# A change to a kernel

A Trainium2 kernel in raw Bass. Each change is traced through the code before it is run; then its result is given, and at the end why.

## The inputs

From the reference program:

~~~python
kernel_name = 'mk_gps_d4_gnn_r8_0fbc34'
~~~

The reference program's inputs, by name, type and shape:

~~~text
x: float32 [1250, 512]
src: int32 [20000]
dst: int32 [20000]
L0_gnn_W: float32 [512, 512]
L0_gnn_b: float32 [512]
L0_mix_ln1_g: float32 [2, 512]
L0_mix_ln1_b: float32 [2, 512]
L0_mix_ln2_g: float32 [2, 512]
L0_mix_ln2_b: float32 [2, 512]
L0_mix_Wq: float32 [2, 512, 512]
L0_mix_bq: float32 [2, 512]
L0_mix_Wk: float32 [2, 512, 512]
L0_mix_bk: float32 [2, 512]
L0_mix_Wv: float32 [2, 512, 512]
L0_mix_bv: float32 [2, 512]
L0_mix_Wo: float32 [2, 512, 512]
L0_mix_bo: float32 [2, 512]
L0_mix_proj: float32 [2, 256, 64]
L0_mix_W1: float32 [2, 512, 2048]
L0_mix_b1: float32 [2, 2048]
L0_mix_W2: float32 [2, 2048, 512]
L0_mix_b2: float32 [2, 512]
L0_ffn_gate_w: float32 [8, 512]
L0_ffn_w1: float32 [8, 512, 128]
L0_ffn_b1: float32 [8, 128]
L0_ffn_w2: float32 [8, 128, 512]
L0_ffn_b2: float32 [8, 512]
L0_ffn_sw1: float32 [512, 512]
L0_ffn_sb1: float32 [512]
L0_ffn_sw2: float32 [512, 512]
L0_ffn_sb2: float32 [512]
L1_gnn_W_l: float32 [512, 512]
L1_gnn_b_l: float32 [512]
L1_gnn_W_r: float32 [512, 512]
L1_gnn_gamma: float32 [512]
L1_gnn_beta: float32 [512]
L1_mix_norm_w: float32 [1, 1, 512]
L1_mix_w_qkv: float32 [512, 1536]
L1_mix_mem_kv: float32 [2, 8, 64, 8]
L1_mix_w_out: float32 [512, 512]
L1_mix_b_out: float32 [512]
L1_mix_out_norm_w: float32 [1, 1, 512]
L1_ffn_gw1: float32 [512, 256]
L1_ffn_gb1: float32 [256]
L1_ffn_gw2: float32 [256, 8]
L1_ffn_gb2: float32 [8]
L1_ffn_we1: float32 [8, 512, 1024]
L1_ffn_be1: float32 [8, 1024]
L1_ffn_we2: float32 [8, 1024, 512]
L1_ffn_be2: float32 [8, 512]
L2_gnn_W1: float32 [512, 512]
L2_gnn_b1: float32 [512]
L2_gnn_W2: float32 [512, 512]
L2_gnn_b2: float32 [512]
L2_mix_Wqkv: float32 [1536, 512]
L2_mix_Wout: float32 [512, 512]
L2_mix_bout: float32 [512]
L2_ffn_gate_w: float32 [512, 8]
L2_ffn_w1: float32 [8, 512, 256]
L2_ffn_w2: float32 [8, 256, 256]
L2_ffn_w3: float32 [8, 256, 512]
L2_ffn_n1: float32 [8, 256]
L2_ffn_n2: float32 [8, 256]
L3_gnn_W: float32 [512, 512]
L3_gnn_b: float32 [512]
L3_mix_W_v: float32 [512, 512]
L3_mix_W_theta: float32 [512, 512]
L3_ffn_gate_w: float32 [8, 512]
L3_ffn_w1: float32 [8, 512, 256]
L3_ffn_b1: float32 [8, 256]
L3_ffn_w2: float32 [8, 256, 512]
L3_ffn_b2: float32 [8, 512]
~~~

## The kernel

This version passes the check below. Parts that the changes do not touch are left out, as marked.

~~~python
from contextlib import ExitStack
import concourse.bass as bass
from concourse import mybir
from concourse.alu_op_type import AluOpType as ALU
ACT = mybir.ActivationFunctionType
F32 = mybir.dt.float32
F16 = mybir.dt.float16
I32 = mybir.dt.int32
AX_X = mybir.AxisListType.X
N = 1250
D = 512
T = 10
R = N // T
# ... lines 14 to 19 left out
HEADS, DH, NBF = 8, 64, 256
NE = 8
DA = DH + 1
UNIT_SLOTS = 2
RAW_SLOTS = 2
ROW_SLOTS = 2
STAGES = 3
WEIGHT_SCALE = 256.0
WS = 1.0 / WEIGHT_SCALE
# ... lines 29 to 56 left out
ROWS = ["L0gb", "bv0", "bo0", "b20", "bv1", "bo1", "b21", "E0", "L0sb2", "L1bout", "L1onw", "gb2", "E1",
# ... lines 58 to 62 left out
TILES = (2 * N + NE * (B - 1)) // B
PICK = 1280
RING_SLOTS = {1: 7, 2: 5, 3: 7}
L2_COLS, L3_COLS = 2560, 2048
ROUTED_AFTER = {1: 39, 2: 45, 3: 46}
STAGED = 4
TILE_ROWS = 6
FIRST_LOADS = {1: 4, 2: 2, 3: 2}
Q1, Q2, Q3 = NE * 4 * KC, NE * L2_COLS // D, NE * L3_COLS // D
SPLIT_AFTER = {4: 8, 5: 8, 16: 8, 17: 8}
SPLIT_AFTER.update({u: 1 for u in [6, 7, 8, 9, 10, 11] + [18, 19, 20, 21, 22, 23, 24, 25, 26, 27, 28, 29]})
assert KC * sum(SPLIT_AFTER.values()) == Q1 + Q2 + Q3
PARTITION_CUTS = [(0, 112), (112, R)]
SEL = 9
PART_ROWS = 72
# ... lines 78 to 84 stand in the diff
    with ctx:
        def sb(name, shape, dt=F32):
            return ctx.enter_context(nc.sbuf_tensor(name, shape, dt))
        sems = {}
        def sem(name):
            if name not in sems:
                sems[name] = ctx.enter_context(nc.semaphore(name))
            return sems[name]
        X = sb("X", [128, T * D])
        ARENA_WIDTHS = [T * D, T * D, KC * N, T * HEADS * DA, KC * N + 2]
        ARENA = sb("ARENA", [128, sum(ARENA_WIDTHS)])
        M, YT, Q, Y, K = (ARENA[:, sum(ARENA_WIDTHS[:i]):sum(ARENA_WIDTHS[:i + 1])] for i in range(5))
        AT = sb("AT", [128, T * N])
# ... lines 98 to 102 left out
        proj = sb("proj", [128, 2, 2 * NBF])
        ident = sb("ident", [128, 128])
        ones = sb("ones", [128, 128])
        tmp = sb("tmp", [128, STAGES, D])
# ... lines 107 to 125 left out
        PS = [ctx.enter_context(nc.psum_tensor(f"ps{i}", [128, 512], F32)) for i in range(8)]
        RING = {"act": [0, 1, 2], "dve": [3, 4, 5], "both": [6, 7]}
        COLUMN_RINGS = ["act", "dve", "act", "dve"]
        A_BANKS = [[0, 1, 2], [3, 4, 5]]
        def nat(buf, t, a=0, b=D):
            return buf[0:R, t * D + a:t * D + b]
        def tr(buf, k, t0, nt, p=128):
# ... lines 133 to 142 left out
        def stack(h, t0, nt, p0=0, p1=128):
# ... lines 144 to 267 left out
        w_tab = proj[:, 0, 320:320 + TILES]
# ... lines 269 to 284 left out
        slot_sb, slot_z = K[:, 4800:4827], K[:, 4854:4881]
# ... lines 286 to 290 left out
        ring3 = [ARENA[:, i * L3_COLS:(i + 1) * L3_COLS].bitcast(F16) for i in range(RING_SLOTS[3])]
# ... lines 292 to 295 left out
        tile_y = [Y[:, 4096 + i * D:4096 + (i + 1) * D] for i in range(2)]
        h1_rows, h2_rows, s_rows = ([Y[:, 2048 + 512 * j + 256 * i:2304 + 512 * j + 256 * i] for i in range(2)] for j in range(3))
        a_T = [Y[:, 3584 + 256 * i:3840 + 256 * i].bitcast(F16).rearrange("p (h k n) -> p h k n", h=2, k=2) for i in range(2)]
        s_T = [ARENA[:, 12800 + 256 * i:13056 + 256 * i].bitcast(F16).rearrange("p (h k n) -> p h k n", h=2, k=2) for i in range(2)]
        a_rows = [ARENA[:, 13312 + 256 * i:13568 + 256 * i] for i in range(3)]
# ... lines 301 to 313 stand in the diff
        column_banks = []
        row_pos = []
        row_release = []
        class Tally:
            def __init__(self):
                self.seen, self.sent, self.last = {}, {}, None
            def more(self, name, n=1):
                self.seen[name] = self.seen.get(name, 0) + n
                return self.seen[name]
            def one(self, name):
                self.sent[name] = self.sent.get(name, 0) + 1
                self.last = (name, self.sent[name])
                return 1
            def latest(self):
                return sem(self.last[0]), self.last[1]
# ... lines 329 to 339 stand in the diff
            for t0, nt in CH:
                eng.wait_ge(sem("result"), t0 + nt)
                eng.dma_start(out[t0 * R:(t0 + nt) * R, :].rearrange("(t p) d -> p t d", p=R)[p0:p1],
                              X[p0:p1, t0 * D:(t0 + nt) * D].rearrange("p (t d) -> p t d", t=nt)).then_inc(sem("out_stored"), 16)
        block = ctx.enter_context(nc.Block())
        @block.tensor
        def _(pe):
            s = Tally()
            given = {r: [] for r in RING}
            promised = {}
            def left(ring):
                log = given[ring]
                if len(log) < len(RING[ring]):
                    return sem("ident"), 1
                before, value = log[len(log) - len(RING[ring])]
                return sem(before), value
            def bank(ring, name):
                log = given[ring]
                promised[name] = promised.get(name, 0) + 1
                log.append((name, promised[name]))
                return PS[RING[ring][(len(log) - 1) % len(RING[ring])]]
            def loaded():
                return sem("quarter_split"), KC * (len(unit_release) + 1)
            def unit():
                u = len(unit_release)
                unit_release.append(None)
                slot = units[:, u % UNIT_SLOTS, :]
# ... lines 367 to 446 left out
                    ins.then_inc(sem("filled_dve"), 1)
# ... lines 448 to 469 left out
                    pe.matmul(banks[dt][0:R, :], at_sel[first][:, dt * R:(dt + 1) * R], x_sel[first], start=False, stop=True).then_inc(sem("filled_dve"), 1)
# ... lines 471 to 493 left out
            pe.wait_ge(sem("ident"), s.more("ident", 1))
# ... lines 495 to 507 left out
            ins.then_inc(sem("filled_dve"), 1)
# ... lines 509 to 514 left out
            ins.then_inc(sem("filled_dve"), 1)
# ... lines 516 to 573 left out
                ins.then_inc(sem("filled_dve"), 1)
# ... lines 575 to 593 left out
                    ins.then_inc(sem("filled_dve"), 1)
# ... lines 595 to 612 left out
                ins.then_inc(sem("filled_dve"), 1)
            for dep in range(2):
# ... lines 615 to 621 left out
                else:
                    gemm_T([(w, "YT", 0)], "heads", by_chunk=True, lows=[first + 4, first + 8, first + 16],
                           after=lambda i_bank: normed_columns(2) if i_bank == 3 else None)
# ... lines 625 to 644 left out
                        pe.transpose(o[0:2, 0:R], kh[:, 2 * hp:2 * hp + 2], ident[0:R, 0:R]).then_inc(sem("filled_dve"), 1)
# ... lines 646 to 649 left out
                        pe.matmul(o[0:R, 0:2], ones[0:2, 0:R], dg2, start=True, stop=True).then_inc(sem("filled_dve"), 1)
# ... lines 651 to 656 left out
                        ins.then_inc(sem("filled_dve"), 1)
# ... lines 658 to 699 left out
                        ins.then_inc(sem("filled_dve"), 1)
# ... lines 701 to 715 left out
                gemm_N("K", lambda k, g: w[:, g, k, :], "residual", between=beside_tiles)
                free(u, "dve")
                normed_columns(1)
                for b in range(4):
# ... lines 720 to 722 left out
                    if b == 0:
                        gemm_T([(w, "YT", 0)], "hT", by_chunk=True, lows=[first + 4, first + 8, first + 16],
                               after=lambda i_bank: normed_columns(2) if i_bank == 3 else None)
# ... lines 726 to 750 left out
                gate_tiles(o, layer, 0, T).then_inc(sem("filled_dve"), 1)
# ... lines 752 to 767 left out
                gate_chunk(len(CH) - 1).then_inc(sem("filled_dve"), 1)
# ... lines 769 to 775 left out
                ins.then_inc(sem("filled_dve"), 1)
# ... lines 777 to 789 left out
                    pe.matmul(o[0:R, :], combT[:, t * R:(t + 1) * R], offset16[:, :], start=True, stop=True).then_inc(sem("filled_dve"), 1)
            def route():
                pe.wait_ge(sem("routing_consts"), 1)
                pe.wait_ge(sem("routing_step"), s.more("routing_step", 1))
# ... lines 794 to 800 left out
                ins.then_inc(sem("filled_dve"), 1)
            def slot_map():
                pe.wait_ge(sem("routing_step"), s.more("routing_step", 1))
# ... lines 804 to 807 left out
                ins.then_inc(sem("filled_dve"), 1)
            def slot_weights():
                pe.wait_ge(sem("routing_step"), s.more("routing_step", 1))
# ... lines 811 to 814 left out
                ins.then_inc(sem("filled_dve"), 1)
                weights_mapped.append(len(given["dve"]))
            def ring_unit(layer, tile, part=0):
                i = len(ring_uses)
                slot = sum(use[0] == layer for use in ring_uses) % RING_SLOTS[layer]
                ring_uses.append([layer, slot, tile, part, None])
                pe.wait_ge(sem(f"ring_loaded{slot}"), 16 * (ring_before(i) + 1))
# ... lines 822 to 824 left out
            def transposed_rows(g, ring):
                slot = g % TILE_ROWS
                pe.wait_ge(sem(f"rows_gathered{slot}"), s.more(f"rows_gathered{slot}", 16))
# ... lines 828 to 834 left out
            def routed_hidden(layer):
# ... lines 836 to 842 left out
                pe.wait_ge(sem("routing_step"), s.more("routing_step", 1))
                transposed_rows(0, "both")
                for g in range(TILES + 1):
# ... lines 846 to 863 left out
                    if g >= 1:
                        pe.wait_ge(sem("lo_T"), s.more("lo_T", halves))
                        pe.wait_ge(*left("dve"))
                        o = bank("dve", "tile_y")
                        expert_row(o, g - 1, False)
                        for b in range(halves):
# ... lines 870 to 872 left out
                            for i, (kk, gw, h) in enumerate(steps):
                                ins = pe.matmul(o[:, :], tile_H[(g - 1) % 2][:, h, b * KC + kk, :], w2[:, gw, kk, :],
# ... lines 875 to 880 stand in the diff
                    return max(2 * g, 1) if i == 0 else min(2 * g + 3, 2 * TILES)
                def rows_T(rows, signal):
# ... lines 883 to 885 left out
                    for kk in range(2):
                        ins = pe.transpose(o[:, kk * 128:(kk + 1) * 128], rows[:, kk * 128:(kk + 1) * 128], ident[:, :])
                    ins.then_inc(sem("filled_act"), 1)
                pe.wait_ge(sem("routing_step"), s.more("routing_step", 1))
                marks["act_banks"] = len(given["act"])
                transposed_rows(0, "act")
                for g in range(TILES + 2):
# ... lines 893 to 911 left out
                    if 1 <= g <= TILES:
# ... lines 913 to 917 left out
                        for i, (kk, gw, h) in enumerate(steps):
                            ins = pe.matmul(o[:, 0:256], a_T[(g - 1) % 2][:, h, kk, :], w2[:, gw, kk, :], start=(i == 0), stop=(i == len(steps) - 1))
                        ins.then_inc(sem("filled_act"), 1)
                    if g >= 2:
# ... lines 922 to 925 left out
                        o = bank("dve", "tile_y")
                        for i, (kk, gw, h) in enumerate(steps):
# ... lines 928 to 933 stand in the diff
                    u, w = unit()
# ... lines 935 to 1044 left out
                    ins.then_inc(sem("filled_dve"), 1)
# ... lines 1046 to 1069 left out
            route()
            slot_map()
# ... lines 1072 to 1077 stand in the diff
                    pe.wait_ge(sem("x_sel"), s.more("x_sel", 1))
# ... lines 1079 to 1085 stand in the diff
                for c in range(len(CH)):
                    pe.wait_ge(*left(ring))
                    columns[k].append(bank(ring, "agg"))
                for q in range(T):
# ... lines 1090 to 1093 left out
                    if k % 2 == 1 and q >= 4:
                        transposed_group(M, "normed", (k // 2 * 6 + q - 4) // KC, (k // 2 * 6 + q - 4) % KC)
# ... lines 1096 to 1101 stand in the diff
                    columns_rest(k)
            pe.wait_ge(sem("agg"), s.more("agg", 12))
# ... lines 1104 to 1115 left out
            route()
            slot_map()
# ... lines 1118 to 1125 stand in the diff
                if t in HS_GROUPS:
                    for k in range(KC):
# ... lines 1128 to 1133 left out
                for i, (k, g, h) in enumerate(steps):
                    ins = pe.matmul(o[0:R, :], th("K", h, k, t, 1), w[:, g, k, :], start=(i == 0), stop=(i == len(steps) - 1))
                ins.then_inc(sem("filled_dve"), 1)
# ... lines 1137 to 1167 left out
            ins.then_inc(sem("filled_dve"), 1)
# ... lines 1169 to 1196 left out
            slot_map()
# ... lines 1198 to 1203 stand in the diff
            s = Tally()
            def evac(ring, name, dst, width, func=ACT.Identity, bias=0.0, scale=1.0, p=128):
                act.wait_ge(sem(f"filled_{ring}"), s.more(f"filled_{ring}"))
                o = s.bank(ring)
                act.activation(dst, o[0:p, 0:width], func, bias=bias, scale=scale).then_inc(sem(name), s.one(name))
# ... lines 1209 to 1211 left out
            def evac_T(dst, name, func=ACT.Identity, bias=None, scale=WS):
                for k, (t0, nt) in STEPS["k"]:
                    evac("act", name, tr(dst, k, t0, nt), nt * R, func, bias(k) if bias else 0.0, scale)
            def staged(name, hi, width, func=ACT.Identity, bias=0.0, scale=1.0):
# ... lines 1216 to 1221 left out
                act.activation(hi, o[:, 0:width], func, bias=bias, scale=scale).then_inc(sem(name), s.one(name))
                lo_total[0] += 1
                lo_signal.append(lo_total[0])
            def evac_direct(dst, order="c", groups=None):
                for k, (t0, nt) in STEPS[order][slice(*groups)] if groups else STEPS[order]:
# ... lines 1227 to 1229 left out
                    act.activation(th(dst, 0, k, t0, nt), o[:, 0:nt * R], ACT.Identity).then_inc(sem("hi_D"), s.one("hi_D"))
            def evac_columns(k):
                for t0, nt in CH:
# ... lines 1233 to 1235 left out
                    act.activation(th("K", 0, k, t0, nt), o[:, 0:nt * R], ACT.Identity).then_inc(sem("hi_D"), s.one("hi_D"))
# ... lines 1237 to 1250 left out
            def square_rows(slots, tiles, beside=()):
                for t in tiles:
                    if t >= 3:
                        act.wait_ge(sem("squares_read"), s.seen["squares_read"] - 2)
                    act.wait_ge(sem("filled_dve"), s.more("filled_dve"))
                    act.activation(slots[t % 3], s.bank("dve")[0:R, :], ACT.Square, scale=NORM_SCALE).then_inc(sem("squares_of"), s.one("squares_of"))
# ... lines 1257 to 1330 left out
                    act.activation(dstv, o[0:R, 0:nt * R].rearrange("p (s d) -> p s d", s=nt), ACT.Copy).then_inc(sem("AT"), s.one("AT"))
# ... lines 1332 to 1442 left out
            def tile_hi(g, ring):
# ... lines 1444 to 1449 stand in the diff
                for g in range(TILES):
                    if g + 1 < TILES:
                        tile_hi(g + 1, "both")
                    act.wait_ge(sem(f"be1_loaded{g % 4}"), s.more(f"be1_loaded{g % 4}", 16))
                    if g >= 2:
                        act.wait_ge(sem("tile_y"), (layer - 1) * TILES + g - 1)
# ... lines 1456 to 1468 left out
            def routed_normed():
                def gelu_squares(rows, sums):
                    act.wait_ge(sem("filled_act"), s.more("filled_act"))
                    o = s.bank("act")
                    act.activation(rows, o[:, 0:256], ACT.Gelu, scale=WS).then_inc(sem("h_rows"), s.one("h_rows"))
                    act.wait_ge(*s.latest())
                    act.activation(sq_rows, rows, ACT.Square, accum_out=sums).then_inc(sem("ss"), s.one("ss"))
                def part_hi(parts):
                    act.wait_ge(sem("filled_act"), s.more("filled_act"))
                    o = s.bank("act")
                    act.activation(parts[:, 0, :, :].rearrange("p k n -> p (k n)"), o[:, 0:256], ACT.Identity).then_inc(sem("part_hi"), s.one("part_hi"))
                s.more("filled_both", TILES)
                tile_hi(0, "act")
                for g in range(TILES + 2):
# ... lines 1483 to 1490 left out
                    if g + 1 < TILES:
                        tile_hi(g + 1, "act")
                    if 1 <= g <= TILES:
# ... lines 1494 to 1499 stand in the diff
            norm_rows(0, X)
            for c in range(2):
                evac_direct("YT", groups=(4 * c, 4 * c + 3))
                norm_rows(c + 1, X)
# ... lines 1504 to 1514 left out
            for t in range(T):
                act.activation(tmp[0:R, 2, :], nat(M, t), ACT.Square, accum_out=small[0:R, 32 + t:33 + t]).then_inc(sem("act_step"), s.one("act_step"))
# ... lines 1517 to 1525 left out
            def batch_norm(k):
                if k == 0:
                    act.wait_ge(sem("bn_affine"), s.more("bn_affine", 1))
                act.activation(M[:, k * N:(k + 1) * N], M[:, k * N:(k + 1) * N], ACT.Relu,
                               bias=colsT[:, 4 + k:5 + k], scale=colsT[:, k:k + 1]).then_inc(sem("bn_relu"), s.one("bn_relu"))
            def linear_attention(layer):
                mem = layer == 1
                for t in range(T):
                    act.wait_ge(sem("qsub"), s.more("qsub", 1))
                    act.activation(tmp[0:R, t % 2, :], tmp[0:R, t % 2, :], ACT.Exp, scale=row_scale[:, t:t + 1] if mem else WS).then_inc(sem("qexp"), s.one("qexp"))
# ... lines 1536 to 1574 left out
            norm_rows(2, X)
            marks[1] = ("normed", s.sent["normed"])
            evac_direct("YT", groups=(7, 12))
            for k in range(2):
                for t0, nt in CH:
                    evac("act", "gateT", tr(Q, k, t0, nt), nt * R, ACT.Relu, col("L1gb1", k), WS)
            act.wait_ge(sem("gate_in"), s.more("gate_in", 1))
            act.activation(small_k(0), small_k(0), ACT.Exp).then_inc(sem("gate_exp"), s.one("gate_exp"))
# ... lines 1583 to 1589 stand in the diff
            for k in range(KC):
                evac_columns(k)
# ... lines 1592 to 1596 left out
            evac_direct("YT")
            act.wait_ge(sem("gate_in"), s.more("gate_in", 1))
# ... lines 1599 to 1604 stand in the diff
            evac_direct("K", groups=(4, 7))
            norm_rows(2, X, M)
            evac_direct("K", groups=(7, 12))
            for t in range(T):
                act.wait_ge(sem("hs"), s.more("hs", 1))
                act.activation(xs(0, t), nat(Y, t), ACT.Identity).then_inc(sem("xs_hi"), s.one("xs_hi"))
            evac("both", "x_sel", x_sel[0], D, p=SEL)
            for t in range(T):
                act.activation(rows16(0, t), nat(M, t), ACT.Identity).then_inc(sem("row_hi"), s.one("row_hi"))
            for part in range(2):
                for k in range(KC):
                    act.activation(sum_junk, th("K", part, k, 0, T), ACT.Identity, accum_out=column_sums[:, part * KC + k:part * KC + k + 1])                        .then_inc(sem("column_sums"), s.one("column_sums"))
# ... lines 1617 to 1620 left out
            for blocks in LOWER:
                act.wait_ge(sem("filled_act"), s.more("filled_act"))
                o = s.bank("act")
                for k, c in blocks:
                    ins = act.activation(square_part("Q", 0, k, 0, k * 128), o[:, c:c + k * 128], ACT.Identity)
                ins.then_inc(sem("lower_hi"), s.one("lower_hi"))
            for k in reversed(range(KC)):
                staged("G", square_part("YT", 0, k), D, scale=WS)
            for k in range(KC):
                staged("G", square_part("Y", 0, k), D, scale=1.0 / (GRAM_SCALE * N * float(D) ** 0.5))
            ln_root()
            evac_direct("YT")
# ... lines 1633 to 1639 stand in the diff
            s = Tally()
            tt, ts, stt = dve.tensor_tensor, dve.tensor_scalar, dve.scalar_tensor_tensor
# ... lines 1642 to 1650 left out
            def ln_tile(src, dst, name, t):
                dve.bn_stats(stats[0:R, t, :], nat(src, t)).then_inc(sem("dve_step"), s.one("dve_step"))
                for t0, nt in CH:
# ... lines 1654 to 1660 left out
                    dve.reciprocal(rstd[0:R, t0:t0 + nt], std[0:R, t0:t0 + nt]).then_inc(sem("dve_step"), s.one("dve_step"))
                    dve.wait_ge(*s.latest())
                    for i in range(t0, t0 + nt):
                        ts(nat(dst, i), nat(src, i), mv[0:R, i, 0:1], rstd[0:R, i:i + 1], ALU.subtract, ALU.mult).then_inc(sem(name), s.one(name))
# ... lines 1665 to 1668 left out
            def ln_scales(src, t, lows=(), normed=None):
                dve.bn_stats(stats[0:R, t, :], nat(src, t)).then_inc(sem("dve_step"), s.one("dve_step"))
                for t0, nt in CH:
# ... lines 1672 to 1680 left out
                    dve.reciprocal(rstd[0:R, t0:t0 + nt], std[0:R, t0:t0 + nt]).then_inc(sem("dve_step"), s.one("dve_step"))
                    dve.wait_ge(*s.latest())
                    stt(mv[0:R, t0:t0 + nt, 1], mv[0:R, t0:t0 + nt, 0], -1.0, rstd[0:R, t0:t0 + nt], ALU.mult, ALU.mult).then_inc(sem("ln_scales"), s.one("ln_scales"))
            staged = [0]
            def low_part(name, lo, hi, width):
                dve.wait_ge(sem(name), s.more(name))
                tt(lo, tmp[:, staged[0] % STAGES, 0:width], hi, ALU.subtract).then_inc(sem("lo_T"), s.one("lo_T"))
# ... lines 1688 to 1693 left out
                    dve.tensor_copy(th("YT", 0, k, t0, nt), wide).then_inc(sem("dve_step"), s.one("dve_step"))
                    dve.wait_ge(*s.latest())
                    tt(th("YT", 1, k, t0, nt), wide, th("YT", 0, k, t0, nt), ALU.subtract).then_inc(sem("lo_T"), s.one("lo_T"))
# ... lines 1697 to 1712 left out
                    dve.wait_ge(sem("filled_dve"), s.more("filled_dve"))
# ... lines 1714 to 1717 left out
                        tt(nat(dst, t), nat(dst, t), b, ALU.add).then_inc(sem("dve_step"), s.one("dve_step"))
# ... lines 1719 to 1736 left out
            dve.wait_ge(sem("iota"), s.more("iota", 1))
# ... lines 1738 to 1741 left out
                ins.then_inc(sem("dve_step"), s.one("dve_step"))
                dve.wait_ge(*s.latest())
            dve.wait_ge(sem("span_tables"), s.more("span_tables", 1))
            dve.wait_ge(sem("filled_dve"), s.more("filled_dve"))
            o = s.bank("dve")
            then(ts(reach, o[0:T, 0:EROWS], tile_from, None, ALU.is_ge))
            stt(reach, o[0:T, EROWS:2 * EROWS], tile_to, reach, ALU.is_lt, ALU.mult).then_inc(sem("read_dve"), s.one("read_dve"))
# ... lines 1749 to 1757 left out
            ts(span_len128, span_len, -ROUND, 128.0, ALU.add, ALU.mult).then_inc(sem("dve_step"), s.one("dve_step"))
# ... lines 1759 to 1768 left out
            dve.wait_ge(sem("filled_dve"), s.more("filled_dve"))
# ... lines 1770 to 1783 left out
            dve.wait_ge(sem("ident"), 1)
# ... lines 1785 to 1792 left out
            dve.wait_ge(sem("AT"), s.more("AT", 3 * T))
            b = row("L0gb")
            def evict_h(t):
                dve.wait_ge(sem("filled_dve"), s.more("filled_dve"))
# ... lines 1797 to 1822 left out
                    dve.wait_ge(sem("filled_dve"), s.more("filled_dve"))
                    o = s.bank("dve")
                    tt(sel_equal, o[0:R, 0:T].unsqueeze(2).to_broadcast([R, T, SEL]), sel_no.unsqueeze(1).to_broadcast([R, T, SEL]), ALU.is_equal).then_inc(sem("read_dve"), s.one("read_dve"))
# ... lines 1826 to 1841 left out
                dve.wait_ge(sem("filled_dve"), s.more("filled_dve"))
# ... lines 1843 to 1846 left out
                tt(nat(X, t), nat(X, t), v, ALU.add).then_inc(sem("dve_step"), s.one("dve_step"))
# ... lines 1848 to 1867 left out
                dve.wait_ge(sem("filled_dve"), s.more("filled_dve"))
# ... lines 1869 to 1888 left out
                    dve.wait_ge(sem("filled_dve"), s.more("filled_dve"))
# ... lines 1890 to 1908 left out
                        dve.tensor_reduce(kmx[0:R, h:h + 2], o[0:R, :].rearrange("p (h m) -> p h m", h=2), AX_X, ALU.max).then_inc(sem("dve_step"), s.one("dve_step"))
# ... lines 1910 to 1914 left out
                        dve.wait_ge(sem("filled_dve"), s.more("filled_dve"))
                        o = s.bank("dve")
                        dve.tensor_reduce(km2, o[0:2, 0:R], AX_X, ALU.max).then_inc(sem("read_dve"), s.one("read_dve"))
# ... lines 1918 to 1920 left out
                        dve.wait_ge(sem("filled_dve"), s.more("filled_dve"))
# ... lines 1922 to 1930 left out
                        dve.wait_ge(sem("filled_dve"), s.more("filled_dve"))
                        o = s.bank("dve")
                        ts(v_eps[:, heads, :].rearrange("p h c -> p (h c)"), o[0:DA, 0:4], 1e-4, None, ALU.mult).then_inc(sem("read_dve"), s.one("read_dve"))
# ... lines 1934 to 1955 left out
                        dve.tensor_reduce(kmx[0:R, h:h + 2], o[0:R, :].rearrange("p (h m) -> p h m", h=2), AX_X, ALU.max).then_inc(sem("dve_step"), s.one("dve_step"))
# ... lines 1957 to 1960 left out
                        dve.wait_ge(sem("filled_dve"), s.more("filled_dve"))
# ... lines 1962 to 2008 left out
            def ranks():
                def step(ins, name="dve_step"):
                    ins.then_inc(sem(name), s.one(name))
                    dve.wait_ge(*s.latest())
# ... lines 2013 to 2020 left out
                tt(slot_pos.rearrange("p (t e) -> p t e", e=NE), o[0:R, 0:T * NE].rearrange("p (t e) -> p t e", e=NE),
                   first_row[0:R].unsqueeze(1).to_broadcast([R, T, NE]), ALU.add).then_inc(sem("read_dve"), s.one("read_dve"))
# ... lines 2023 to 2041 left out
                def step(ins, name="dve_step"):
                    ins.then_inc(sem(name), s.one(name))
                    dve.wait_ge(*s.latest())
# ... lines 2045 to 2057 left out
            def expert_rows_in_parts(name):
                def step(ins, name="dve_step"):
                    ins.then_inc(sem(name), s.one(name))
                    dve.wait_ge(*s.latest())
                j = ROWS.index(name)
                dve.wait_ge(sem(f"row_loaded{j % ROW_SLOTS}"), 16 * (j // ROW_SLOTS + 1))
                slot = row_slots[:, j % ROW_SLOTS, :]
                step(ts(slot[0:40], slot[0:40], WEIGHT_SCALE, None, ALU.mult))
                step(dve.tensor_copy(expert_rows16[0:40, :], slot[0:40]))
                step(tt(expert_rows16[32:40, :], slot[32:40], expert_rows16[32:40, :], ALU.subtract))
            def expert_rows(name):
                def step(ins, name="dve_step"):
                    ins.then_inc(sem(name), s.one(name))
                    dve.wait_ge(*s.latest())
                row_free(name)
                step(ts(tile_row16, expert_of[0:40, :], row_expert[0:40, :], None, ALU.is_equal), "routing_step")
                dve.wait_ge(sem("filled_dve"), s.more("filled_dve"))
                o = s.bank("dve")
# ... lines 2076 to 2081 stand in the diff
                   ALU.subtract).then_inc(sem("tile_lo"), s.one("tile_lo"))
            def tile_out(layer, g):
                dve.wait_ge(sem("filled_dve"), s.more("filled_dve"))
# ... lines 2085 to 2091 stand in the diff
                tile_lo(0, s.bank("both"))
                for g in range(TILES + 1):
# ... lines 2094 to 2096 left out
                    if g < TILES:
                        for b in range(halves):
                            low_part("tile_h", tile_H[g % 2][:, 1, b * KC:b * KC + ocs, :].rearrange("p k n -> p (k n)"),
# ... lines 2100 to 2105 stand in the diff
                    return s.bank("act")
                def part_lo(parts, o):
                    dve.wait_ge(sem("part_hi"), s.more("part_hi"))
                    tt(parts[:, 1, :, :].rearrange("p k n -> p (k n)"), o[:, 0:256], parts[:, 0, :, :].rearrange("p k n -> p (k n)"),
                       ALU.subtract).then_inc(sem("part_lo"), s.one("part_lo"))
                scales = {}
                s.seen["filled_act"] = marks["act_banks"]
                tile_lo(0, next_act())
                for g in range(TILES + 2):
# ... lines 2115 to 2122 left out
                    if g < TILES:
                        dve.wait_ge(sem("filled_both"), s.more("filled_both"))
# ... lines 2125 to 2132 stand in the diff
                        stt(s_rows[(g - 1) % 2], h2_rows[(g - 1) % 2], rms2[(g - 1) % 2], scales[g - 1][:, 256:512], ALU.mult, ALU.mult)\
# ... lines 2134 to 2153 stand in the diff
                    x_low(normed, i)
# ... lines 2155 to 2157 left out
                def step(ins, name="dve_step"):
                    ins.then_inc(sem(name), s.one(name))
                    dve.wait_ge(*s.latest())
# ... lines 2161 to 2509 left out
        def _(pool):
            pool.memset(ident[:, :], 0.0).then_inc(sem("pool_step"), 1)
            pool.wait_ge(sem("pool_step"), 1)
            pool.affine_select(out=ident[:, :], in_=ident[:, :], compare_op=ALU.not_equal, fill=1.0, base=0,
                               pattern=[[-1, 128]], channel_multiplier=1).then_inc(sem("ident"), 1)
# ... lines 2515 to 2537 left out
            def split_quarter(hi, lo, name, gain=1.0):
# ... lines 2539 to 2545 left out
                pool.tensor_tensor(lo, r, hi, ALU.subtract).then_inc(sem(name), 1)
                step[0] += 2
                quarter[0] += 1
            def routing_constants():
# ... lines 2550 to 2565 left out
                for p in (0, 32):
                    pool.iota(row_expert[p:p + NE, :], pattern=[[1, 1]], base=0, channel_multiplier=1, allow_small_or_imprecise_dtypes=True).then_inc(sem("pool_step"), 1)
                    step[0] += 1
                    pool.wait_ge(sem("pool_step"), step[0])
                pool.affine_select(out=tri8, in_=tri8, compare_op=ALU.is_gt, fill=0.0, base=0, pattern=[[1, NE], [-1, NE]],
                                   channel_multiplier=0).then_inc(sem("routing_consts"), 1)
# ... lines 2572 to 2576 left out
            def routed_experts(layer):
# ... lines 2578 to 2584 left out
                def scatter(g):
                    pool.wait_ge(sem("tile_y"), (layer - 1) * TILES + g + 1)
                    pool.indirect_dma_start(picks_d, bass.IndirectOffsetOnAxis(ap=pick_i[:, g:g + 1], axis=0), tile_y[g % 2], None)\
                        .then_inc(sem(f"picks_stored{g % 2}"), 16)
                def rms(sums, out, signal, name):
                    pool.wait_ge(sem(signal), ps.more(signal))
                    pool_step(pool.tensor_scalar(mean_sq, sums, 1.0 / (256 * WS * WS), 1e-6 / (WS * WS), ALU.mult, ALU.add))
                    pool.tensor_tensor(out, mean_sq, neg_half, ALU.pow).then_inc(sem(name), 1)
                    pool.wait_ge(sem(name), ps.one(name) and ps.sent[name])
                pool.wait_ge(sem("slots"), layer)
# ... lines 2595 to 2600 stand in the diff
                        rms(ss1[g % 2], rms1[g % 2], "ss", "rms")
# ... lines 2602 to 2608 stand in the diff
            for u in range(N_UNITS):
# ... lines 2610 to 2635 left out
        def _(sp):
            sp.dma_start(edges_i[0], src_in.rearrange("(r c) -> r c", r=EROWS)).then_inc(sem("edges_loaded"), 16)
            sp.dma_start(edges_i[1], dst_in.rearrange("(r c) -> r c", r=EROWS)).then_inc(sem("edges_loaded"), 16)
            for p0, p1 in PARTITION_CUTS:
                sp.dma_start(X[p0:p1, :].rearrange("p (t d) -> p t d", t=T), x_in.rearrange("(t p) d -> p t d", p=R)[p0:p1]).then_inc(sem("x_loaded"), 16)
            sp.dma_start(cols[:, :], cols_in[:, :]).then_inc(sem("cols_loaded"), 16)
            def load_row(j):
                name, slot = ROWS[j], row_slots[:, j % ROW_SLOTS, :]
                if j >= ROW_SLOTS:
                    sp.wait_ge(sem(row_release[j - ROW_SLOTS][0]), row_release[j - ROW_SLOTS][1])
                if name[0] == "E":
                    sp.dma_start(slot[0:40, :], eb_in[int(name[1])]).then_inc(sem(f"row_loaded{j % ROW_SLOTS}"), 16)
                elif name == "gb2":
                    sp.dma_start(slot[0:R, 0:NE], gb2_in.partition_broadcast(R)).then_inc(sem(f"row_loaded{j % ROW_SLOTS}"), 16)
# ... lines 2650 to 2752 left out
def _layout(a):
# ... lines 2754 to 2804 left out
    proj = a["L0_mix_proj"].transpose(0, 2, 1)
# ... lines 2806 to 2821 left out
~~~

## The check

Each version is built for the chip and then run in the instruction-level simulator with its race detector on. The run must end, and the outputs must be finite and agree with the reference within bounds. A version can fail by a data race, a semaphore race, a deadlock, NaN or inf, wrong values, a read of memory that it has not written, or a refusal by the build. The simulator fills memory that was never written with NaN and refuses most reads of bytes that still belong to an earlier tile.

## Change 1, to the kernel above

~~~diff
--- before.py
+++ after.py
@@ -78,7 +78,12 @@
 MAX16 = 2048
 ADJ_STORES, ADJ_LOADS = 3 * len(PARTITION_CUTS) + 1, 2 * len(PARTITION_CUTS) + 1
 AT_END, ALO_END, SEL_END, XSEL_END = T * N // 2, T * N // 2 + N // 2, T * N // 2 + N // 2 + 80, T * N // 2 + N // 2 + 80 + D // 2
-PICK_CHUNKS = [(0, 2), (2, 4), (6, 4)]
+PICK_CHUNKS = [(0, 3), (3, 2), (5, 5)]
+KEPT = [TILES - 2, TILES - 1]
+FIRST_HALF = T // 2
+MAPS_AT = 20
+SUMMED_BY_DVE = {1: 3, 2: 3, 3: 5}
+SECOND_HALF_AT = {1: 6144, 2: 5120, 3: 0}
 HS_GROUPS = {2: 1, 4: 2}
 def build(nc, x_in, src_in, dst_in, units_in, moe_in, be1_in, cols_in, rows_in, eb_in, gb2_in, proj_in, out):
     ctx = ExitStack()
@@ -301,13 +306,24 @@
         sq_rows = ARENA[:, 14080:14336]
         ss1, ss2, rms1, rms2 = ([ARENA[:, 14400 + 2 * j + i:14401 + 2 * j + i] for i in range(2)] for j in range(4))
         mean_sq = ARENA[:, 14408:14409]
-        back = [YT[:, :], ARENA[:, 2 * T * D:3 * T * D]]
+        kept_w = proj[:, 0, 436:438]
+        kept_y = [tile_y[g % 2].bitcast(F16).rearrange("p (h n) -> p h n", h=2) for g in KEPT]
+        token_iota = K[:, 2048:2048 + N // 2].bitcast(F16)
+        token_maps = {layer: [(tmp.rearrange("p i n -> p (i n)") if layer == 2 else K[:, 2673:2673 + N])[:, i * N // 2:(i + 1) * N // 2].bitcast(F16) for i in range(2)]
+                      for layer in (1, 2, 3)}
+        def back(layer, k, t, n=1, p0=0, p1=R):
+            if t < FIRST_HALF:
+                a = XSEL_END + (k * FIRST_HALF + t) * D
+                return AT[p0:p1, a:a + n * D]
+            a = SECOND_HALF_AT[layer] + (k * FIRST_HALF + t - FIRST_HALF) * D
+            return ARENA[p0:p1, a:a + n * D]
+        kept_banks = {}
         unit_release = []
         ring_uses = []
         def ring_before(i):
             return sum(ring_uses[j][1] == ring_uses[i][1] for j in range(i))
         def pick_stores(layer, g):
-            return (layer - 1) * (TILES - TILES // 2 if g % 2 == 0 else TILES // 2) + g // 2 + 1
+            return (layer - 1) * sum(i % 2 == g % 2 for i in range(TILES - len(KEPT))) + g // 2 + 1
         marks = {}
         weights_mapped = []
         direct_banks = []
@@ -329,11 +345,16 @@
             def bank(self, ring):
                 return PS[RING[ring][(self.seen[f"filled_{ring}"] - 1) % len(RING[ring])]]
         def load_picks(eng, layer, k):
-            for g in (TILES - 2, TILES - 1):
+            for g in (KEPT[0] - 2, KEPT[0] - 1):
                 eng.wait_ge(sem(f"picks_stored{g % 2}"), 16 * pick_stores(layer, g))
             for c, (t0, nt) in enumerate(PICK_CHUNKS):
+                if t0 == FIRST_HALF:
+                    width = L2_COLS if layer == 2 else 2048
+                    for slot in range(SECOND_HALF_AT[layer] // width, (SECOND_HALF_AT[layer] + 2 * FIRST_HALF * D - 1) // width + 1):
+                        last = [use[4] for use in ring_uses if use[0] == layer and use[1] == slot][-1]
+                        eng.wait_ge(sem(last[0]), last[1])
                 for p0, p1 in PARTITION_CUTS:
-                    eng.dma_start(back[k][p0:p1, t0 * D:(t0 + nt) * D].rearrange("p (t d) -> p t d", t=nt),
+                    eng.dma_start(back(layer, k, t0, nt, p0, p1).rearrange("p (t d) -> p t d", t=nt),
                                   picks_d[k * PICK:k * PICK + N, :].rearrange("(p t) d -> p t d", t=T)[p0:p1, t0:t0 + nt, :])\
                         .then_inc(sem(f"picks_back{c}"), 16)
         def store_result(eng, p0, p1):
@@ -875,6 +896,25 @@
                                                 start=False, stop=(b == halves - 1 and i == len(steps) - 1))
                             ring_free(u, "dve")
                         ins.then_inc(sem("filled_dve"), 1)
+                        kept_banks[layer, g - 1] = len(given["dve"])
+            def token_sums(layer, tiles):
+                if 0 in tiles:
+                    pe.wait_ge(sem("routing_step"), s.more("routing_step", 1))
+                    pe.wait_ge(sem("tile_y"), layer * TILES)
+                for t in tiles:
+                    by_dve = t < SUMMED_BY_DVE[layer]
+                    if not by_dve:
+                        chunk = [c for c, (t0, _) in enumerate(PICK_CHUNKS) if t0 <= t][-1]
+                        pe.wait_ge(sem(f"picks_back{chunk}"), 16 * 2 * len(PARTITION_CUTS) * layer)
+                    pe.wait_ge(*left("dve"))
+                    o = bank("dve", "result" if layer == 3 else "read_dve")
+                    for i in range(2):
+                        for h in range(2):
+                            ins = pe.matmul(o[0:R, :], token_maps[layer][i][:, t * R:(t + 1) * R], kept_y[i][:, h, :], start=(i == 0 and h == 0), stop=(by_dve and i == 1 and h == 1))
+                    if not by_dve:
+                        for k in range(2):
+                            ins = pe.matmul(o[0:R, :], ident[0:R, 0:R], back(layer, k, t), start=False, stop=(k == 1))
+                    ins.then_inc(sem("filled_dve"), 1)
             def routed_normed():
                 taken = {}
                 def part_los(g, i):
@@ -928,6 +968,7 @@
                             ins = pe.matmul(o[:, :], s_T[(g - 2) % 2][:, h, kk, :], w3[:, gw, kk, :], start=(i == 0), stop=(i == len(steps) - 1))
                         ring_free(u, "dve")
                         ins.then_inc(sem("filled_dve"), 1)
+                        kept_banks[2, g - 2] = len(given["dve"])
             def experts(n_units, per_unit, name="read_dve", biases=None, gate=None):
                 for b in range(n_units):
                     pe.wait_ge(*loaded())
@@ -1072,6 +1113,7 @@
             uses_row()
             slot_weights()
             routed_hidden(1)
+            token_sums(1, range(0, 7))
             columns = []
             def columns_rest(k):
                 if k == 0:
@@ -1079,7 +1121,7 @@
                 for c, (t0, nt) in enumerate(CH):
                     pe.matmul(columns[k][c][:, 0:nt * R], x_sel[0][:, k * 128:(k + 1) * 128], at_sel[0][:, t0 * R:(t0 + nt) * R], start=False, stop=True)\
                         .then_inc(sem(f"filled_{COLUMN_RINGS[k]}"), 1)
-            marks["column_banks"] = len(given["dve"])
+            marks["column_banks"] = len(given["dve"]) + 3
             for k in range(KC):
                 ring = COLUMN_RINGS[k]
                 columns.append([])
@@ -1096,6 +1138,8 @@
                     for part in range(2):
                         for c, (t0, nt) in enumerate(CH):
                             pe.matmul(columns[k][c][:, 0:nt * R], xs(part, q)[:, k * 128:(k + 1) * 128], at(q, t0 * R, (t0 + nt) * R), start=(q == 0 and part == 0), stop=False)
+                    if k == 0 and q < 3:
+                        token_sums(1, [7 + q])
                 if k == 0:
                     select_x()
                 else:
@@ -1118,8 +1162,10 @@
             uses_row()
             slot_weights()
             routed_normed()
+            token_sums(2, range(0, 7))
             for k in range(KC):
                 transposed_group(M, "normed", 0, k)
+            token_sums(2, range(7, T))
             pe.wait_ge(*loaded())
             u, w = unit()
             for t in range(T):
@@ -1198,6 +1244,7 @@
             uses_row()
             slot_weights()
             routed_hidden(3)
+            token_sums(3, range(T))
             assert len(unit_release) == N_UNITS and len(row_pos) == len(ROWS)
         @block.scalar
         def _(act):
@@ -1444,6 +1491,11 @@
                 act.wait_ge(sem(f"filled_{ring}"), s.more(f"filled_{ring}"))
                 o = s.bank(ring)
                 act.activation(tile_T[g % 2][:, 0, :, :].rearrange("p k n -> p (k n)"), o[:, :], ACT.Identity).then_inc(sem("tile_hi"), s.one("tile_hi"))
+            def kept_hi(layer, i):
+                act.wait_ge(sem("filled_dve"), kept_banks[layer, KEPT[i]])
+                o = PS[RING["dve"][(kept_banks[layer, KEPT[i]] - 1) % len(RING["dve"])]]
+                act.wait_ge(sem(f"picks_stored{KEPT[i] % 2}"), 16 * pick_stores(layer, KEPT[i] - 2))
+                act.activation(kept_y[i][:, 0, :], o[:, :], ACT.Identity, scale=kept_w[:, i:i + 1]).then_inc(sem("tile_hi"), s.one("tile_hi"))
             def routed_hidden(layer, func):
                 halves, ocs, bias_at = (2, KC, 0) if layer == 1 else (1, 2, 0)
                 tile_hi(0, "both")
@@ -1494,6 +1546,8 @@
                         if g >= 3:
                             act.wait_ge(sem("s_rows"), g - 2)
                         gelu_squares(h2_rows[(g - 1) % 2], ss2[(g - 1) % 2])
+                    if g == TILES:
+                        kept_hi(2, 0)
             def combT_evac():
                 for t0, nt in CH:
                     evac("act", "combT", combT[:, t0 * R:(t0 + nt) * R], nt * R, p=PART_ROWS)
@@ -1583,7 +1637,9 @@
             act.wait_ge(sem("gate_in"), s.more("gate_in", 1))
             act.activation(GATE_D, GATE_D, ACT.Exp).then_inc(sem("gate_exp"), s.one("gate_exp"))
             routed_hidden(1, ACT.Gelu)
+            kept_hi(1, 0)
             load_picks(act, 1, 1)
+            kept_hi(1, 1)
             ln_root(M, split=True)
             s.seen["filled_dve"] = marks["column_banks"]
             evac("both", "x_sel", x_sel[0], D, p=SEL)
@@ -1599,6 +1655,7 @@
             act.activation(GATE_D, GATE_D, ACT.Exp).then_inc(sem("gate_exp"), s.one("gate_exp"))
             routed_normed()
             load_picks(act, 2, 1)
+            kept_hi(2, 1)
             norm_rows(0, X, M)
             evac_direct("K", groups=(0, 4))
             norm_rows(1, X, M)
@@ -1633,7 +1690,9 @@
             act.wait_ge(sem("gate_in"), s.more("gate_in", 1))
             act.activation(GATE_D, GATE_D, ACT.Exp).then_inc(sem("gate_exp"), s.one("gate_exp"))
             routed_hidden(3, ACT.Gelu_apprx_tanh)
+            kept_hi(3, 0)
             load_picks(act, 3, 1)
+            kept_hi(3, 1)
             store_result(act, *PARTITION_CUTS[1])
         @block.vector
         def _(dve):
@@ -2076,6 +2135,7 @@
                 step(stt(pick_i, o[:, 2 * TILES:3 * TILES], float(PICK), slot_sb, ALU.mult, ALU.add))
                 step(dve.tensor_copy(w_tab, o[:, 0:TILES]))
                 step(tt(w_tab, w_tab, o[:, TILES:2 * TILES], ALU.add), "read_dve")
+                step(ts(kept_w, w_tab[:, KEPT[0]:TILES], WS, None, ALU.mult))
             def tile_lo(g, o):
                 dve.wait_ge(sem("tile_hi"), s.more("tile_hi"))
                 tt(tile_T[g % 2][:, 1, :, :].rearrange("p k n -> p (k n)"), o[:, :], tile_T[g % 2][:, 0, :, :].rearrange("p k n -> p (k n)"),
@@ -2085,7 +2145,24 @@
                 o = s.bank("dve")
                 if g >= 2:
                     dve.wait_ge(sem(f"picks_stored{g % 2}"), 16 * pick_stores(layer, g - 2))
+                if g in KEPT:
+                    i = g - KEPT[0]
+                    dve.wait_ge(sem("tile_hi"), s.more("tile_hi"))
+                    stt(kept_y[i][:, 1, :], o[:, :], kept_w[:, i:i + 1], kept_y[i][:, 0, :], ALU.mult, ALU.subtract).then_inc(sem("tile_y"), s.one("tile_y"))
+                    return
                 ts(tile_y[g % 2], o[:, :], w_tab[:, g:g + 1], WS, ALU.mult, ALU.mult).then_inc(sem("tile_y"), s.one("tile_y"))
+            def token_columns(layer):
+                dve.wait_ge(sem("routing_consts"), 1 + layer)
+                for i, g in enumerate(KEPT):
+                    ins = ts(token_maps[layer][i], token_iota, slot_sb[:, g:g + 1], None, ALU.is_equal)
+                ins.then_inc(sem("routing_step"), s.one("routing_step"))
+            def early_picks(layer, tiles):
+                for t in tiles:
+                    chunk = [c for c, (t0, _) in enumerate(PICK_CHUNKS) if t0 <= t][-1]
+                    dve.wait_ge(sem(f"picks_back{chunk}"), 16 * 2 * len(PARTITION_CUTS) * layer)
+                    for k in range(2):
+                        tt(nat(X, t), nat(X, t), back(layer, k, t), ALU.add).then_inc(sem("dve_step"), s.one("dve_step"))
+                        dve.wait_ge(*s.latest())
             def routed_hidden(layer):
                 halves, ocs = (2, KC) if layer == 1 else (1, 2)
                 s.more("filled_both")
@@ -2100,6 +2177,12 @@
                                      tile_H[g % 2][:, 0, b * KC:b * KC + ocs, :].rearrange("p k n -> p (k n)"), ocs * B)
                     if g >= 1:
                         tile_out(layer, g - 1)
+                    if g == MAPS_AT:
+                        token_columns(layer)
+                    if g == TILES - 1 and layer == 1:
+                        early_picks(layer, range(SUMMED_BY_DVE[layer]))
+                if layer == 3:
+                    early_picks(layer, range(SUMMED_BY_DVE[layer]))
             def routed_normed():
                 def next_act():
                     s.more("filled_act")
@@ -2125,8 +2208,10 @@
                         scales[g] = s.bank("both")
                         dve.wait_ge(sem("rms"), s.more("rms"))
                         stt(a_rows[g % 3], h1_rows[g % 2], rms1[g % 2], scales[g][:, 0:256], ALU.mult, ALU.mult).then_inc(sem("a_rows"), s.one("a_rows"))
-                    if g >= 2:
+                    if g >= 2 and g != TILES:
                         tile_out(2, g - 2)
+                    if g == MAPS_AT:
+                        token_columns(2)
                     if 1 <= g <= TILES:
                         next_act()
                         dve.wait_ge(sem("rms"), s.more("rms"))
@@ -2134,20 +2219,17 @@
                             .then_inc(sem("dve_step"), s.one("dve_step"))
                         dve.wait_ge(*s.latest())
                         tt(s_rows[(g - 1) % 2], s_rows[(g - 1) % 2], a_rows[(g - 1) % 3], ALU.add).then_inc(sem("s_rows"), s.one("s_rows"))
+                    if g == TILES:
+                        tile_out(2, g - 2)
+                early_picks(2, range(SUMMED_BY_DVE[2]))
             def add_picks(layer, after=None, tiles=range(T)):
-                name = "dve_step" if after else "result"
-                for c, (t0, nt) in enumerate(PICK_CHUNKS):
-                    if t0 in tiles:
-                        dve.wait_ge(sem(f"picks_back{c}"), 16 * 2 * len(PARTITION_CUTS) * layer)
-                    for t in range(t0, t0 + nt):
-                        if t not in tiles:
-                            continue
-                        tt(nat(X, t), nat(X, t), nat(back[0], t), ALU.add).then_inc(sem("dve_step"), s.one("dve_step"))
+                name = "read_dve" if after else "result"
+                for t in tiles:
+                    dve.wait_ge(sem("filled_dve"), s.more("filled_dve"))
+                    tt(nat(X, t), nat(X, t), s.bank("dve")[0:R, :], ALU.add).then_inc(sem(name), s.one(name))
+                    if after:
                         dve.wait_ge(*s.latest())
-                        tt(nat(X, t), nat(X, t), nat(back[1], t), ALU.add).then_inc(sem(name), s.one(name))
-                        if after:
-                            dve.wait_ge(*s.latest())
-                            after(t)
+                        after(t)
             def ln_split(src, normed, t):
                 ln_scales(src, t, [3] if t == 7 else [6, 7] if t == T - 1 else [], normed)
                 for i in {4: [0], 5: [1], 6: [2], 8: [4, 5], 9: [8, 9]}.get(t, []):
@@ -2595,6 +2677,7 @@
                 pool.wait_ge(sem("rows_stored"), 16 * layer * len(CH) * len(PARTITION_CUTS))
                 for g in range(TILE_ROWS):
                     gather(g)
+                pool.iota(token_iota.rearrange("p (t r) -> p t r", r=R), pattern=[[1, T], [T, R]], base=0, channel_multiplier=0, allow_small_or_imprecise_dtypes=True).then_inc(sem("routing_consts"), 1)
                 lag = 2 if layer == 2 else 0
                 for g in range(TILES + lag):
                     if layer == 2 and g < TILES:
@@ -2602,7 +2685,8 @@
                     if layer == 2 and 1 <= g <= TILES:
                         rms(ss2[(g - 1) % 2], rms2[(g - 1) % 2], "ss", "rms")
                     if g >= lag:
-                        scatter(g - lag)
+                        if g - lag not in KEPT:
+                            scatter(g - lag)
                         if g - lag + TILE_ROWS < TILES:
                             gather(g - lag + TILE_ROWS)
             staged_n = 0
~~~

### Trace

1. The diff in order.
 - Constants: `PICK_CHUNKS` becomes (0,3),(3,2),(5,5). `KEPT`, `MAPS_AT`, `SUMMED_BY_DVE` and `SECOND_HALF_AT` are new.
 - Views: `kept_w` in `proj`, `kept_y` over `tile_y`, `token_iota` in K, `token_maps` in K or `tmp`, and `back` in AT and ARENA. `pick_stores` counts fewer stores.
 - `load_picks` waits on tiles 23 and 24 and on ring releases.
 - PE: `token_sums` and `kept_banks`; `column_banks` + 3.
 - ScalarE: `kept_hi`.
 - VectorE: `kept_w`, a kept branch in `tile_out`, `token_columns`, `early_picks`, and `add_picks` from PSUM.
 - Pool: an iota per layer, and no scatter for kept tiles.

2. Sizes. With B = 128, `TILES` = (2500 + 1016)//128 = 27 and `KEPT` = [25, 26]. `kept_y[0]` is `tile_y[1]`, and `kept_y[1]` is `tile_y[0]`. Each has 512 fp32 columns, which is 1024 fp16 as 2 x 512. `token_iota` is K 2048:2673, and the maps end at K 3923, below `slot_sb` at 4800. In layer 2 the maps take 1250 of the 1536 columns of `tmp`. AT: `XSEL_END` = 6250+625+80+256 = 7211, plus 5120 is 12331, under 12500. All fit.

3. Store counts. Tiles 0..24 give 13 even and 12 odd stores per layer. `pick_stores(1,24)` = 13 and `pick_stores(1,23)` = 12; layer 2 starts from 13 and 12. Pool issues exactly these. `picks_back{c}` receives 2 cuts x 2 engines x 16 = 64 per layer, and each reader waits for 64*layer. The counts agree.

4. Do rows of `picks_d` stay unwritten when tiles 25 and 26 are not scattered? `load_picks` reads all N rows for each k, and no printed line zeroes them. Tile 25 would be occupied only if the eight experts needed 26 tiles, meaning 26*128 - 2500 = 828 padding rows out of at most 1016. Random counts give about 508. If tiles fill from the front, the last two are empty and tiles 0..24 write every token row. The allocation lines are left out. This stays a data-dependent exposure.

5. Values of a kept tile. `kept_w` = w*WS; hi = o*kept_w in fp16; lo = o*kept_w - hi. The iota value is t + 10*r, matching the row order "(p t)", and 1249 is exact in fp16. The map [slot, token] as stationary operand gives out[token] = map.T @ kept_y. The sum is the one the scatter made.

6. `tile_hi` counts. ScalarE increments 27 times for tiles and then twice in `kept_hi`. VectorE waits in `tile_lo` 27 times, then in `tile_out(25)` and `tile_out(26)`. In layers 1 and 3 the last `tile_lo` is at g = 25 and `tile_out(25)` at g = 26, so the order matches. In layer 2 `kept_hi(2,0)` stands at ScalarE's g = 27, after the squares of tile 26. VectorE moves `tile_out(25)` to the end of g = 27. PE issues the tile-26 hidden product before the tile-25 output product there, so no cycle shows.

7. Does the ring wait in `load_picks` block `kept_hi(layer,1)`, which comes later on ScalarE? A slot last used by tile 26's output would be released only by `filled_dve` of that product.
 - Layer 1: slots 6144//2048 = 3 to 11263//2048 = 5. Four units a tile follow from `Q1`; the last order is 98,99 (hidden 25), 100,101 (output 24), 102,103 (hidden 26), 104,105 (output 25), 106,107 (output 26). Modulo 7, slots 3, 4, 5 are units 101, 102, 103, and output 26 sits in slots 1 and 2.
 - Layer 2: one unit a tile, slots 2 and 3 hold tiles 22 and 23; tile 26 is in slot 1.
 - Layer 3: slots 0..2 hold tiles 21..23; tile 26 is in slot 5.
 The chosen offsets avoid the slots of tile 26's output.

8. `early_picks(1, ...)` at g = 26 waits for chunk 0. ScalarE reaches that load after `kept_hi(1,0)`, which needs only PE's tile 25 product. The load needs stores 23 and 24, whose `tile_y` values 24 and 25 are already posted. VectorE's low parts of tile 26 come earlier in the same trip. `tile_out(26)` follows at g = 27. This proceeds.

9. PSUM. `kept_hi` and `tile_out` read the same dve bank. VectorE waits for the completed `tile_hi`, and PE reuses the bank only after `tile_y`, so the two engines never meet there. The Trainium skill's PSUM page calls two engines on one bank and quadrant a collision even for reads; this wait prevents it. In `token_sums` the first matmul has start=True and the last of the group has stop=True on both branches.

10. Interleave in layer 1. Tokens 0..6 come first; tokens 7, 8, 9 follow q = 0, 1, 2 of k = 0. VectorE makes the low parts 0, 1, 2 in `ln_split` after tiles 4, 5, 6, so PE's q = 2 needs nothing beyond tile 6. Column ring k = 0 is "act"; the three dve banks taken there explain `column_banks` + 3. K is overwritten by `evac_columns` only after PE has passed the token products, so the maps live long enough.

11. Layer 2: tokens 7..9 follow four transposes of group 0. `evac_direct("K")` writes K before those tokens, and the maps are in `tmp` for this layer. Whether VectorE must free a transpose bank before adding tile 7 depends on left-out lines. The printed `norm_rows(0, X, M)` precedes `evac_direct("K", groups=(0, 4))`, and no printed wait closes a loop.

12. Semaphores. `routing_step` gains one increment per layer in `token_columns` and one PE wait after the layer's opening wait. `routing_consts` becomes 1 + layer, matching one Pool iota each. `read_dve` and `result` in `add_picks` match the names PE gives the banks; `result` reaches 10.

13. Writers and lifetimes. `kept_hi` waits for store KEPT[i]-2 before overwriting `tile_y`. PE waits for `tile_y` = 27*layer, covering both halves of `kept_y`. `kept_w` is written before `tile_lo(0)`, whose signal leads to the products that ScalarE awaits. Operands are legal: Pool touches only SBUF, and PE reads only SBUF.

14. The riskiest new accesses are the AT area past 7211 and the unscattered rows. The printed waits order the former after stores 23 and 24; the latter matters only with an occupied tile 25. The ring-release question closes by slot arithmetic. The forecast is a pass, with remaining doubt in left-out neighbours of AT, K and `proj`.

Verdict before the run: it passes the check (chance of passing: 77 in 100).

### Result

The version passed the check. It also gave the right result on a Trainium2 chip.

## Why change 1 passed

A near version failed with a data race:

~~~text
RaceCondition: Single-core race (core 0)
WRITE(ARENA) without proper synchronization with prior op READ(ARENA) that updates picks_stored1 to 192, but this WRITE only waited on picks_stored1 >= 176. The prior op is SDMA packets on SWDGE queue 0 (qPoolDynamic) engines 0,1,2,3,4,5,6,7,8,9,10,11,12,13,14,15 (#50 on engine 0).
Prior Instruction I-33620 :  PL DMACopy out=[dt.float32@picks_d_set:[[512, 6016], [1, 512]]] in=[dt.float32@ARENA_set+19848:[[25442, 128], [1, 512]], dt.int32@proj_set+399:[[1024, 128], [1, 1]], R[Pool_last_index_33618]] queue=qPoolDynamic mode=Copy oob_is_err=True cce_op=AluOpType.bypass single_packet=False ant_dge_precooked=False  update:S[picks_stored1]+=16
[cut]
~~~

From that version to this one:

~~~diff
--- before.py
+++ after.py
@@ -1495,4 +1495,5 @@
                 act.wait_ge(sem("filled_dve"), kept_banks[layer, KEPT[i]])
                 o = PS[RING["dve"][(kept_banks[layer, KEPT[i]] - 1) % len(RING["dve"])]]
+                act.wait_ge(sem(f"picks_stored{KEPT[i] % 2}"), 16 * pick_stores(layer, KEPT[i] - 2))
                 act.activation(kept_y[i][:, 0, :], o[:, :], ACT.Identity, scale=kept_w[:, i:i + 1]).then_inc(sem("tile_hi"), s.one("tile_hi"))
             def routed_hidden(layer, func):
~~~

The easiest place to break is reuse of `tile_y`. `kept_y[0]` views `tile_y[1]`, and tile 23's scatter reads that same buffer. Y starts at ARENA column 15240, so `tile_y[1]` starts at 15240 + 4096 + 512 = 19848, the address in the message.

`kept_hi` is a new ScalarE writer of the buffer. VectorE's wait in `tile_out(25)` stands before its wait for `tile_hi`, but it does not protect this write, because `kept_hi` waits for nothing that VectorE signals after it. The bank wait on `filled_dve` shows only that PE finished tile 25's product; it says nothing about the DMA.

The added `act.wait_ge(sem(f"picks_stored{KEPT[i] % 2}"), 16 * pick_stores(layer, KEPT[i] - 2))` closes this. For layer 1 and i = 0 it waits for 16 * 12 = 192, the twelfth odd store, tile 23. The near version lacked that line. Its message names the read that raises `picks_stored1` to 192 and a write that had only waited for 176, tile 21's store. The cut message does not name the writing instruction; from the one-line difference it is likely `kept_hi(1, 0)`.

The deciding rule is that an engine may overwrite a buffer only once it knows the DMA reading it complete, here by that DMA's full completion count. The message enforces it, and the Trainium skill's DMA page says only the full increment signals completion. PSUM banks and store counts also close on the printed lines.

The trace in hindsight. The forecast was right. Step 13 holds the deciding fact, that `kept_hi` "waits for store KEPT[i]-2 before overwriting `tile_y`", though step 14 ranks other accesses as riskier. Step 8 is false where it says `kept_hi(1,0)` "needs only PE's tile 25 product": it also waits for `picks_stored1` at 192. Tile 23's `tile_y` is already posted, so no cycle follows.

Step 4's worry over unscattered rows rested on left-out allocation lines and a guess at random counts; the result settles it for the tested inputs only. Step 11 and the AT, K and `proj` neighbours in step 14 also rested on left-out lines. The simulator and chip runs showed no fault there.

To carry over. When a change gives another engine a first write into a buffer that an outgoing DMA reads, check that this engine knows that DMA complete before the write, for example by a wait for its full count, itself or through a signal that another engine sends after such a wait, since a later wait on the old writer does not cover it.
